# A change to a kernel

A Trainium2 kernel in Tile for eight cores. Each change is traced through the code before it is run; then its result is given, and at the end why.

## The inputs

From the reference program:

~~~python
kernel_name = 'mk_xattn_ffn_d1_seqx_r4_385b17'
~~~

The reference program's inputs, by name, type and shape, before any split over the cores:

~~~text
x: bfloat16 [8, 256, 256]
ctx_1024: bfloat16 [8, 256, 256]
L0_xattn_w_q: bfloat16 [256, 256]
L0_xattn_w_k: bfloat16 [256, 256]
L0_xattn_w_v: bfloat16 [256, 256]
L0_ffn_base_W: bfloat16 [256, 256]
L0_ffn_base_b: bfloat16 [256]
L0_ffn_disc_mu: bfloat16 [8, 256]
L0_ffn_disc_sigma: bfloat16 [8, 256]
L0_ffn_down_W: bfloat16 [8, 256, 64]
L0_ffn_down_b: bfloat16 [8, 64]
L0_ffn_up_W: bfloat16 [8, 64, 256]
L0_ffn_up_b: bfloat16 [8, 256]
L0_ffn_conv_W: bfloat16 [8, 256, 256]
L0_ffn_conv_b: bfloat16 [8, 256]
~~~

## The kernel

This version passes the check below.

~~~python
import concourse.bass as bass
import concourse.tile as tile
from concourse import mybir
from concourse.kernels.custom_comms.operand import get_peer_info
from concourse.libnrt import PhysicalAddress
from contextlib import ExitStack
BF = mybir.dt.bfloat16
F32 = mybir.dt.float32
ACTF = mybir.ActivationFunctionType
ALU = mybir.AluOpType
AX = mybir.AxisListType
ET = mybir.EngineType
ALL = ("core_a", "core_b", "hbm")
EPS = 1e-5
def input_shard_spec():
    return {
        "x": (ALL, None, None),
        "ctx_1024": (ALL, None, None),
        "L0_ffn_up_W": (ALL, None, None),
        "L0_ffn_up_b": (ALL, None),
        "L0_ffn_conv_W": (ALL, None, None),
        "L0_ffn_conv_b": (ALL, None),
    }
def kernel(tc, ins, outs):
    nc = tc.nc
    out = outs[0]
    ins = {k: a[tuple(slice(None) for _ in a.shape)] for k, a in ins.items()}
    x, ctx = ins["x"], ins["ctx_1024"]
    wq, wk, wv = ins["L0_xattn_w_q"], ins["L0_xattn_w_k"], ins["L0_xattn_w_v"]
    bw, bb = ins["L0_ffn_base_W"], ins["L0_ffn_base_b"]
    mu, sg = ins["L0_ffn_disc_mu"], ins["L0_ffn_disc_sigma"]
    dw, db = ins["L0_ffn_down_W"], ins["L0_ffn_down_b"]
    uw, ub = ins["L0_ffn_up_W"], ins["L0_ffn_up_b"]
    cw, cb = ins["L0_ffn_conv_W"], ins["L0_ffn_conv_b"]
    with ExitStack() as es:
        sb = es.enter_context(tc.tile_pool(name="sb", bufs=1))
        ps = es.enter_context(tc.tile_pool(name="ps", bufs=1, space=bass.MemoryType.PSUM))
        V, A, G, PE, SP = nc.vector, nc.scalar, nc.gpsimd, nc.tensor, nc.sync
        def T(shape, dt, name):
            return sb.tile(shape, dt, name=name)
        cnt = [0]
        def P(dt, tag):
            cnt[0] += 1
            return ps.tile([128, 512 if dt == F32 else 1024], dt, name=f"p{cnt[0]}_{tag}", tag=tag, bufs=1)
        def v2(p, n=256):
            return p[:, : 2 * n].rearrange("p (c n) -> p c n", c=2)
        x_sb = T([128, 2, 256], BF, "x_sb")
        ctx_sb = T([128, 2, 256], BF, "ctx_sb")
        wk_sb = T([128, 2, 256], BF, "wk_sb")
        wq_sb = T([128, 2, 256], BF, "wq_sb")
        wv_sb = T([128, 2, 256], BF, "wv_sb")
        bw_sb = T([128, 2, 256], BF, "bw_sb")
        cw_sb = T([128, 2, 256], BF, "cw_sb")
        uw_sb = T([128, 256], BF, "uw_sb")
        dw_sb = T([128, 2, 8, 64], BF, "dw_sb")
        mt_in = T([128, 256], BF, "mt_in")
        db_in = T([128, 128], BF, "db_in")
        b2_sb = T([128, 256], BF, "b2_sb")
        wt = T([128, 256], BF, "wt")
        ident = T([128, 128], BF, "ident")
        umask = T([128, 128], BF, "umask")
        onesf = T([128, 1], F32, "onesf")
        uwT = T([128, 2, 2, 64], BF, "uwT")
        halves = T([128, 2], F32, "halves")
        eps256 = T([128, 1], F32, "eps256")
        def rows(ap):
            return ap.rearrange("(c p) h -> p c h", p=128)
        def kdim(ap):
            return ap.rearrange("(p c) h -> p c h", c=2)
        with tc.manual_schedule(engines={ET.PE, ET.DVE, ET.Activation, ET.SP, ET.Pool}):
            V.memset(wt[:], 1.0)
            for t_ in (mt_in, db_in, b2_sb, uw_sb):
                V.memset(t_[:], 0.0)
            SP.dma_start(out=x_sb[:], in_=rows(x[0]))
            SP.dma_start(out=ctx_sb[:], in_=rows(ctx[0]))
            SP.dma_start(out=wk_sb[:], in_=kdim(wk))
            SP.dma_start(out=wq_sb[:], in_=kdim(wq))
            SP.dma_start(out=wv_sb[:], in_=kdim(wv))
            SP.dma_start(out=cw_sb[:], in_=rows(cw[0]))
            SP.dma_start(out=uw_sb[0:64, :], in_=uw[0])
            SP.dma_start(out=bw_sb[:], in_=rows(bw))
            for c in range(2):
                SP.dma_start(out=dw_sb[:, c], in_=dw.rearrange("e (p c) r -> c p e r", c=2)[c])
            par = A.partition_id() & 1
            A.preload_act_table_set("natural_log_exp_and_others")
            G.affine_select(
                out=ident[:], in_=wt[:, :128], compare_op=ALU.is_equal, fill=0.0, base=0,
                pattern=[[-1, 128]], channel_multiplier=1,
            )
            G.dma_start(out=mt_in[0:8, :], in_=mu)
            G.dma_start(out=mt_in[8:16, :], in_=sg)
            G.dma_start(out=mt_in[16:17, :], in_=ub)
            G.dma_start(out=db_in[0:4, :], in_=db.rearrange("(a b) r -> a (b r)", b=2))
            G.dma_start(out=b2_sb[0:1, :], in_=cb)
            G.dma_start(out=b2_sb[1:2, :], in_=bb.unsqueeze(0))
            V.memset(umask[:], 0.0)
            G.affine_select(
                out=umask[:], in_=umask[:], compare_op=ALU.is_ge, fill=-1e30, base=0,
                pattern=[[-1, 128]], channel_multiplier=1,
            )
            V.memset(onesf[:], 1.0)
            V.memset(eps256[:], EPS * 256)
            b_all = T([128, 8, 256], BF, "b_all")
            V.memset(halves[:], 0.0)
            V.memset(halves[0:64, 0:1], 1.0)
            V.memset(halves[64:128, 1:2], 1.0)
            V.memset(b_all[:], 0.0)
            warm = P(F32, "u0")
            def fill(n, w=None):
                w = warm if w is None else w
                for _ in range(n):
                    PE.matmul(w[:, :256], wt[:, :128], wt[:], start=True, stop=True)
            fill(10)
            st1 = T([128, 2, 6], F32, "st1")
            mv1 = T([128, 2, 2], F32, "mv1")
            xm = T([128, 1], F32, "xm")
            junk = T([128, 256], BF, "junk")
            xc = T([128, 2, 256], BF, "xc")
            A.activation(junk[:], x_sb[:, 1, :], ACTF.Copy, scale=1.0 / 256, accum_out=xm[:])
            V.bn_stats(st1[:, 0, :], x_sb[:, 0, :])
            V.bn_aggr(mv1[:, 0, :], st1[:, 0, :])
            V.tensor_scalar(out=xc[:, 1, :], in0=x_sb[:, 1, :], scalar1=xm[:], scalar2=None, op0=ALU.subtract)
            V.tensor_scalar(out=xc[:, 0, :], in0=x_sb[:, 0, :], scalar1=mv1[:, 0, 0:1], scalar2=None, op0=ALU.subtract)
            def tr(pt, src, rc):
                for c in range(2):
                    PE.transpose(
                        pt[:, c, rc * 128 : rc * 128 + 128],
                        src.rearrange("t (p c) -> t c p", c=2)[:, c, :],
                        ident[:],
                    )
            pc = [P(BF, "tp0"), P(BF, "sc0")]
            for c in range(2):
                for t in range(2):
                    PE.transpose(
                        pc[c][:, t * 128 : (t + 1) * 128],
                        ctx_sb[:, t, :].rearrange("t (p c) -> t c p", c=2)[:, c, :], ident[:],
                    )
            ctxT = T([128, 2, 256], BF, "ctxT")
            A.copy(ctxT[:, 0, :], pc[0][:, :256])
            V.tensor_copy(ctxT[:, 1, :], pc[1][:, :256])
            px = v2(P(BF, "tp1"))
            for t in (1, 0):
                tr(px, xc[:, t, :], t)
            xT = T([128, 2, 256], BF, "xT")
            V.tensor_copy(xT[:], px)
            V.bn_stats(st1[:, 1, :], x_sb[:, 1, :])
            V.bn_aggr(mv1[:, 1, :], st1[:, 1, :])
            pk = [P(F32, "mm0"), P(F32, "mm1")]
            kT = T([128, 2, 256], BF, "kT")
            for mc in range(2):
                for c in range(2):
                    PE.matmul(
                        pk[mc][:, :256], wk_sb[:, c, mc * 128 : (mc + 1) * 128], ctxT[:, c, :],
                        start=c == 0, stop=c == 1,
                    )
            A.copy(kT[:, 0, :], pk[0][:, :256])
            V.tensor_copy(kT[:, 1, :], pk[1][:, :256])
            qT = T([128, 2, 256], BF, "qT")
            ln1 = T([128, 2], F32, "ln1")
            rs1 = T([128, 2], F32, "rs1")
            for t in (0, 1):
                tt = slice(t * 128, (t + 1) * 128)
                pq = [P(F32, "sc0" if t else "u0"), P(F32, "sc1" if t else "u1")]
                for mc in range(2):
                    for c in range(2):
                        PE.matmul(
                            pq[mc][:, :128], wq_sb[:, c, mc * 128 : (mc + 1) * 128], xT[:, c, tt],
                            start=c == 0, stop=c == 1,
                        )
                for mc in range(2):
                    (V.tensor_copy if t else A.copy)(qT[:, mc, tt], pq[mc][:, :128])
            A.activation(ln1[:], mv1[:, :, 1], ACTF.Ln, bias=eps256[:], scale=256.0)
            A.activation(rs1[:], ln1[:], ACTF.Exp, scale=-0.5)
            pcw = v2(P(BF, "tp0"))
            for t in range(2):
                tr(pcw, cw_sb[:, t, :], t)
            cwT = T([128, 2, 256], BF, "cwT")
            A.copy(cwT[:], pcw)
            pu = v2(P(BF, "tp1"), 128)
            tr(pu, uw_sb[:], 0)
            A.copy(uwT[:], pu[:, :, :64].unsqueeze(2).to_broadcast([128, 2, 2, 64]))
            bwT = T([128, 2, 256], BF, "bwT")
            sc = [None, None]
            for t in (0, 1):
                n = 128 * (t + 1)
                s = P(F32, f"mm{t}")
                sc[t] = s
                if t:
                    for c in range(2):
                        PE.matmul(s[:, :128], qT[:, c, 128:], kT[:, c, :128], start=c == 0, stop=c == 1)
                PE.matmul(s[:, n - 128 : n], ident[:], umask[:], start=True, stop=False)
                for c in range(2):
                    PE.matmul(
                        s[:, n - 128 : n], qT[:, c, t * 128 : (t + 1) * 128], kT[:, c, n - 128 : n],
                        start=False, stop=c == 1,
                    )
            pv = v2(P(F32, "u1"))
            for mc in range(2):
                for c in range(2):
                    PE.matmul(
                        pv[:, mc, :], ctxT[:, c, mc * 128 : (mc + 1) * 128], wv_sb[:, c, :],
                        start=c == 0, stop=c == 1,
                    )
            pmisc = P(BF, "sc0")
            pm_ = pmisc[:, :256].rearrange("p (c r) -> p c r", c=2)
            pdb = pmisc[:, 256:384]
            tr(pm_, mt_in[:], 0)
            PE.transpose(pdb, db_in[:], ident[:])
            pdb = pdb[:, 0:4]
            v = T([128, 2, 256], BF, "v")
            ubT = T([128, 2], BF, "ubT")
            pmz = P(F32, "sc1")
            pbi = pmz[:, 256:]
            for c in range(2):
                PE.matmul(
                    pmz[:, :256], uwT[:, c].rearrange("p a r -> p (a r)"), cwT[:, c, :],
                    start=c == 0, stop=c == 1,
                )
            pbw = v2(P(BF, "tp0"))
            for t in range(2):
                tr(pbw, bw_sb[:, t, :], t)
            nm = T([128, 2], F32, "nm")
            nm2 = T([128, 2], F32, "nm2")
            rsum = T([128, 2], F32, "rsum")
            rinv = T([128, 2], F32, "rinv")
            erq = T([128, 2], F32, "erq")
            pr = T([128, 2, 256], BF, "pr")
            xr = T([128, 2, 256], BF, "xr")
            pT = T([128, 3, 128], BF, "pT")
            mtT = T([128, 2, 17], F32, "mtT")
            dbT = T([128, 4], F32, "dbT")
            mz = T([128, 256], BF, "mz")
            mb = T([1, 256], BF, "mb")
            for t in (0, 1):
                n = 128 * (t + 1)
                c1 = slice(t, t + 1)
                V.tensor_reduce(nm[:, c1], sc[t][:, :n], axis=AX.X, op=ALU.max, negate=True)
                V.tensor_mul(nm2[:, c1], nm[:, c1], rs1[:, c1])
                A.activation(
                    pr[:, t, :n], sc[t][:, :n], ACTF.Exp, bias=nm2[:, c1], scale=rs1[:, c1],
                    accum_out=rsum[:, c1],
                )
                if t == 0:
                    A.copy(ubT[:], pm_[:, :, 16])
            V.tensor_copy(v[:, 0, :], pv[:, 0, :])
            A.copy(v[:, 1, :], pv[:, 1, :])
            pp = [P(BF, "mm0"), P(BF, "tp1")]
            u = [P(F32, "u0"), P(F32, "u1")]
            def ptr(t):
                for s in range(t + 1):
                    PE.transpose(pp[t][:, s * 128 : (s + 1) * 128], pr[:, t, s * 128 : (s + 1) * 128], ident[:])
                V.tensor_copy(
                    pT[:, t : 2 * t + 1, :], pp[t][:, : 128 * (t + 1)].rearrange("p (s n) -> p s n", n=128)
                )
            def xrs(t):
                V.tensor_scalar(
                    out=xr[:, t, :], in0=x_sb[:, t, :], scalar1=rsum[:, t : t + 1], scalar2=None, op0=ALU.mult
                )
            def xrmm(t):
                PE.matmul(u[t][:, :256], ident[:], xr[:, t, :], start=True, stop=False)
            def pvmm(t):
                for s in range(t + 1):
                    PE.matmul(u[t][:, :256], pT[:, t + s, :], v[:, s, :], start=False, stop=s == t)
            xrs(0)
            ptr(0)
            PE.matmul(pbi[:, :256], wt[:, :128], b2_sb[:], start=True, stop=False)
            for c in range(2):
                PE.matmul(
                    pbi[:, :256], ubT[:, c : c + 1].to_broadcast([128, 128]), cwT[:, c, :],
                    start=False, stop=c == 1,
                )
            xrmm(0)
            xrs(1)
            ptr(1)
            pvmm(0)
            A.activation(mz[:], pmz[:, :256], ACTF.Copy, scale=halves[:, bass.ds(par, 1)])
            A.copy(mb[:], pbi[:1, :256])
            A.copy(mtT[:], pm_[:, :, :17])
            A.copy(dbT[:], pdb)
            xrmm(1)
            m_all = T([128, 8, 256], BF, "m_all")
            with tc.collective(replica_groups=[list(range(8))], shared_outs=[m_all[:], b_all[:1]], sems=2) as cc:
                rm, rb = cc.sems
                im = cc.remote_dma_broadcast_einops(m_all[:], mz[:], remote_sem=rm, repeat="R p f -> S p R f")
                ib = cc.remote_dma_broadcast_einops(b_all[:1], mb[:], remote_sem=rb, repeat="R p f -> S p R f")
                cc.wait_inc(rm, im, acquire=[m_all[:]])
                cc.wait_inc(rb, ib, acquire=[b_all[:1]])
            tb = T([128, 3, 2, 8], F32, "tb")
            sq = T([128, 2, 8], F32, "sq")
            iv = T([128, 2, 8], F32, "iv")
            mui = T([128, 2, 8], F32, "mui")
            st2 = T([128, 2, 6], F32, "st2")
            mv2 = T([128, 2, 2], F32, "mv2")
            ln2 = T([128, 2], F32, "ln2")
            rs2 = T([128, 2], F32, "rs2")
            z = T([128, 2, 256], BF, "z")
            zq = T([128, 2, 256], BF, "zq")
            zT = T([128, 2, 256], BF, "zT")
            x1 = T([128, 2, 256], F32, "x1")
            pl = P(F32, "sc1")[:1, :8]
            pz = [v2(P(BF, "sc0"), 128), v2(P(BF, "tp1"), 128)]
            fl = P(F32, "mm0")
            V.bn_stats(st2[:, 0, :], u[0][:, :256])
            pvmm(1)
            fill(9, fl)
            V.tensor_mul(sq[:], mtT[:, :, 8:16], mtT[:, :, 8:16])
            V.scalar_tensor_tensor(
                out=erq[:], in0=rsum[:], scalar=EPS, in1=rsum[:], op0=ALU.mult, op1=ALU.mult
            )
            V.bn_aggr(mv2[:, 0, :], st2[:, 0, :])
            V.bn_stats(st2[:, 1, :], u[1][:, :256])
            V.bn_aggr(mv2[:, 1, :], st2[:, 1, :])
            V.reciprocal(iv[:], sq[:])
            G.tensor_mul(mui[:], mtT[:, :, 0:8], iv[:])
            G.tensor_mul(tb[:, 2], mui[:], mtT[:, :, 0:8])
            G.tensor_single_scalar(tb[:, 2], tb[:, 2], -256.0, op=ALU.mult)
            G.tensor_single_scalar(tb[:, 0], mui[:], 2.0, op=ALU.mult)
            G.tensor_single_scalar(tb[:, 1], iv[:], -1.0, op=ALU.mult)
            for t in (0, 1):
                c1 = slice(t, t + 1)
                A.activation(ln2[:, c1], mv2[:, t, 1:2], ACTF.Ln, bias=erq[:, c1])
                A.activation(rs2[:, c1], ln2[:, c1], ACTF.Exp, scale=-0.5)
            for t in (0, 1):
                V.tensor_scalar(
                    out=z[:, t, :], in0=u[t][:, :256], scalar1=mv2[:, t, 0:1], scalar2=rs2[:, t : t + 1],
                    op0=ALU.subtract, op1=ALU.mult,
                )
            A.activation(zq[:, 0, :], z[:, 0, :], ACTF.Square)
            V.tensor_mul(zq[:, 1, :], z[:, 1, :], z[:, 1, :])
            V.reciprocal(rinv[:], rsum[:])
            for t in (0, 1):
                tr(pz[t], z[:, t, :], 0)
                A.copy(zT[:, :, t * 128 : (t + 1) * 128], pz[t])
                if t == 0:
                    for w in (m_all, b_all):
                        PE.matmul(fl[:, :1], wt[:, :128], w[:, 0, :1], start=True, stop=True)
            h = T([128, 4, 256], BF, "h")
            ph = [P(F32, g) for g in ("mm1", "mm0", "tp1")]
            py = [None, None]
            def base(t, tag):
                py[t] = P(F32, tag)
                for c in range(2):
                    PE.matmul(
                        py[t][:, :256], zT[:, c, t * 128 : (t + 1) * 128], bwT[:, c, :],
                        start=c == 0, stop=False,
                    )
            def down(a, t):
                tt = slice(t * 128, (t + 1) * 128)
                for c in range(2):
                    PE.matmul(
                        ph[a][:, tt],
                        dw_sb[:, c].rearrange("p e r -> p (e r)")[:, 128 * a : 128 * a + 128],
                        zT[:, c, tt], start=c == 0, stop=c == 1,
                    )
            def relu(a, eng):
                if eng is A:
                    A.activation(h[:, a, :], ph[a][:, :256], ACTF.Relu, bias=dbT[:, a : a + 1])
                else:
                    V.tensor_scalar(
                        out=h[:, a, :], in0=ph[a][:, :256], scalar1=dbT[:, a : a + 1], scalar2=0.0,
                        op0=ALU.add, op1=ALU.max,
                    )
            down(0, 0)
            pst = P(F32, "sc0")[:, :4].rearrange("p (s c) -> p s c", s=2)
            for c in range(2):
                for si, src in ((0, z), (1, zq)):
                    for t in (0, 1):
                        PE.matmul(
                            pst[:, si, c : c + 1],
                            src[:, t, :].rearrange("t (p c) -> t c p", c=2)[:, c, :],
                            wt[:, :1], start=t == 0, stop=t == 1,
                        )
            S = T([128, 2, 2], F32, "S")
            V.tensor_copy(S[:], pst)
            V.tensor_scalar(out=x1[:, 0, :], in0=u[0][:, :256], scalar1=rinv[:, 0:1], scalar2=None, op0=ALU.mult)
            A.copy(bwT[:], pbw)
            down(1, 0)
            down(0, 1)
            ph.append(P(F32, "sc0"))
            relu(0, A)
            for c in range(2):
                PE.matmul(pl, onesf[:], tb[:, 2, c, :], start=c == 0, stop=False)
            for c in range(2):
                for si in range(2):
                    PE.matmul(
                        pl, S[:, si, c : c + 1], tb[:, si, c, :], start=False, stop=(c == 1 and si == 1)
                    )
            for a_ in range(1, 4):
                if a_ >= 2:
                    down(a_, 0)
                down(a_, 1)
                if a_ < 3:
                    relu(a_, A)
            mx8 = T([1, 8], F32, "mx8")
            ix8 = T([1, 8], mybir.dt.uint32, "ix8")
            V.max(mx8[:], pl)
            V.max_index(ix8[:], mx8[:], pl)
            relu(3, V)
            base(0, "u0")
            A.activation(x1[:, 1, :], u[1][:, :256], ACTF.Copy, scale=rinv[:, 1:2])
            base(1, "tp0")
            e = PE.value_load(ix8[0:1, 0:1]) & 7
            o_sb = T([128, 2, 256], BF, "o_sb")
            for t in (0, 1):
                PE.matmul(
                    py[t][:, :256], wt[:, :128], b_all[:, bass.ds(e, 1), :], start=False, stop=False
                )
            for t in (0, 1):
                PE.matmul(
                    py[t][:, :256],
                    h[:].rearrange("p a n -> p (a n)")[:, bass.ds((e & 6) * 128 + t * 128, 128)],
                    m_all[:, bass.ds(e, 1), :],
                    start=False, stop=True,
                )
            for t in (0, 1):
                V.tensor_add(o_sb[:, t, :], py[t][:, :256], x1[:, t, :])
        gath = T([128, 8, 2, 256], BF, "gath")
        pieces = [(t, p) for t in (0, 1) for p in (0, 64)]
        with tc.collective(
            replica_groups=[list(range(8))], shared_outs=[gath[:]], sems=len(pieces)
        ) as cc:
            sems = cc.sems
            for arm in tc.SwitchCoreId([ET.Pool, ET.SP]):
                r = arm.logical % 8
                root = arm.logical - r
                def addr(lg):
                    return next(
                        PhysicalAddress(arm.pa.node_id, arm.pa.rid, p)
                        for p in range(8)
                        if PhysicalAddress(arm.pa.node_id, arm.pa.rid, p).to_logical() == lg
                    )
                if r:
                    info = get_peer_info(arm.pa, addr(root))
                    for i, (t, p) in enumerate(pieces):
                        cc.remote_dma(
                            gath[p : p + 64, r, t, :], o_sb[p : p + 64, t, :], remote_sem=sems[i],
                            pid=info.peer_pid, routing_id=info.peer_routing_id,
                            dma_engine_mask=info.peer_dma_mask,
                        )
                else:
                    total = 0
                    for q in range(1, 8):
                        total += bin(get_peer_info(addr(root + q), arm.pa).peer_dma_mask & 0xFFFF).count("1")
                    cc.wait_entry_barrier(synchronizes=[gath[:]])
                    for t in (0, 1):
                        SP.dma_start(out=out[0, t * 128 : (t + 1) * 128, :], in_=o_sb[:, t, :])
                    for i, (t, p) in enumerate(pieces):
                        cc.wait_inc(sems[i], total, acquire=[gath[p : p + 64, :, t, :]])
                        SP.dma_start(
                            out=out[1:8, t * 128 + p : t * 128 + p + 64, :].rearrange("q p d -> p q d"),
                            in_=gath[p : p + 64, 1:8, t, :],
                        )
~~~

## The check

Each version is built for the chip and then run in the instruction-level simulator with its race detector on. The run must end, and the outputs must be finite and agree with the reference within bounds. A version can fail by a data race, a semaphore race, a deadlock, NaN or inf, wrong values, a read of memory that it has not written, or a refusal by the build. The simulator fills memory that was never written with NaN and refuses most reads of bytes that still belong to an earlier tile. Tile gives a tile its slot at its first write; tiles of one tag take their slots in the order in which the code first writes them, while other ready work may be reordered; a deadlock over slots is found when the kernel is built. The race detector takes semaphore waits and drains, with what follows from them, as order. Queue order serves between TensorE's matmuls and transposes, except in the row-tile case below; on another engine it does not order a compute instruction's write after an earlier compute instruction's read, whatever the distance. It also counts as data races, when nothing orders them, two engines on one PSUM bank and 32-partition quadrant, reads included; two matmuls from different row tiles of one tiling mode into one bank and quadrant; and two Pool instructions in which different Q7 cores both read or both write the same 16 partitions, the cores being counted from each operand's start partition. A wait on an engine's compute instruction covers its earlier compute instructions. Most reads of SBUF or PSUM bytes last written under another tensor's name are refused, padding included.

## Change 1, to the kernel above

~~~diff
--- before.py
+++ after.py
@@ -208,7 +208,7 @@
             PE.transpose(pdb, db_in[:], ident[:])
             pdb = pdb[:, 0:4]
             v = T([128, 2, 256], BF, "v")
-            ubT = T([128, 2], BF, "ubT")
+            mtT = T([128, 2, 17], BF, "mtT")
             pmz = P(F32, "sc1")
             pbi = pmz[:, 256:]
             for c in range(2):
@@ -227,7 +227,6 @@
             pr = T([128, 2, 256], BF, "pr")
             xr = T([128, 2, 256], BF, "xr")
             pT = T([128, 3, 128], BF, "pT")
-            mtT = T([128, 2, 17], F32, "mtT")
             dbT = T([128, 4], F32, "dbT")
             mz = T([128, 256], BF, "mz")
             mb = T([1, 256], BF, "mb")
@@ -241,9 +240,14 @@
                     accum_out=rsum[:, c1],
                 )
                 if t == 0:
-                    A.copy(ubT[:], pm_[:, :, 16])
+                    A.copy(mtT[:], pm_[:, :, :17])
             V.tensor_copy(v[:, 0, :], pv[:, 0, :])
             A.copy(v[:, 1, :], pv[:, 1, :])
+            tb = T([128, 3, 2, 8], F32, "tb")
+            sq = T([128, 2, 8], F32, "sq")
+            iv = T([128, 2, 8], F32, "iv")
+            mui = T([128, 2, 8], F32, "mui")
+            G.tensor_mul(sq[:], mtT[:, :, 8:16], mtT[:, :, 8:16])
             pp = [P(BF, "mm0"), P(BF, "tp1")]
             u = [P(F32, "u0"), P(F32, "u1")]
             def ptr(t):
@@ -266,16 +270,21 @@
             PE.matmul(pbi[:, :256], wt[:, :128], b2_sb[:], start=True, stop=False)
             for c in range(2):
                 PE.matmul(
-                    pbi[:, :256], ubT[:, c : c + 1].to_broadcast([128, 128]), cwT[:, c, :],
+                    pbi[:, :256], mtT[:, c, 16:17].to_broadcast([128, 128]), cwT[:, c, :],
                     start=False, stop=c == 1,
                 )
             xrmm(0)
             xrs(1)
+            V.reciprocal(iv[:], sq[:])
+            G.tensor_mul(mui[:], mtT[:, :, 0:8], iv[:])
+            G.tensor_mul(tb[:, 2], mui[:], mtT[:, :, 0:8])
+            G.tensor_single_scalar(tb[:, 2], tb[:, 2], -256.0, op=ALU.mult)
+            G.tensor_single_scalar(tb[:, 0], mui[:], 2.0, op=ALU.mult)
+            G.tensor_single_scalar(tb[:, 1], iv[:], -1.0, op=ALU.mult)
             ptr(1)
             pvmm(0)
             A.activation(mz[:], pmz[:, :256], ACTF.Copy, scale=halves[:, bass.ds(par, 1)])
             A.copy(mb[:], pbi[:1, :256])
-            A.copy(mtT[:], pm_[:, :, :17])
             A.copy(dbT[:], pdb)
             xrmm(1)
             m_all = T([128, 8, 256], BF, "m_all")
@@ -285,10 +294,6 @@
                 ib = cc.remote_dma_broadcast_einops(b_all[:1], mb[:], remote_sem=rb, repeat="R p f -> S p R f")
                 cc.wait_inc(rm, im, acquire=[m_all[:]])
                 cc.wait_inc(rb, ib, acquire=[b_all[:1]])
-            tb = T([128, 3, 2, 8], F32, "tb")
-            sq = T([128, 2, 8], F32, "sq")
-            iv = T([128, 2, 8], F32, "iv")
-            mui = T([128, 2, 8], F32, "mui")
             st2 = T([128, 2, 6], F32, "st2")
             mv2 = T([128, 2, 2], F32, "mv2")
             ln2 = T([128, 2], F32, "ln2")
@@ -302,20 +307,15 @@
             fl = P(F32, "mm0")
             V.bn_stats(st2[:, 0, :], u[0][:, :256])
             pvmm(1)
-            fill(9, fl)
-            V.tensor_mul(sq[:], mtT[:, :, 8:16], mtT[:, :, 8:16])
+            fill(10, fl)
+            for c in range(2):
+                PE.matmul(pl, onesf[:], tb[:, 2, c, :], start=c == 0, stop=False)
             V.scalar_tensor_tensor(
                 out=erq[:], in0=rsum[:], scalar=EPS, in1=rsum[:], op0=ALU.mult, op1=ALU.mult
             )
             V.bn_aggr(mv2[:, 0, :], st2[:, 0, :])
             V.bn_stats(st2[:, 1, :], u[1][:, :256])
             V.bn_aggr(mv2[:, 1, :], st2[:, 1, :])
-            V.reciprocal(iv[:], sq[:])
-            G.tensor_mul(mui[:], mtT[:, :, 0:8], iv[:])
-            G.tensor_mul(tb[:, 2], mui[:], mtT[:, :, 0:8])
-            G.tensor_single_scalar(tb[:, 2], tb[:, 2], -256.0, op=ALU.mult)
-            G.tensor_single_scalar(tb[:, 0], mui[:], 2.0, op=ALU.mult)
-            G.tensor_single_scalar(tb[:, 1], iv[:], -1.0, op=ALU.mult)
             for t in (0, 1):
                 c1 = slice(t, t + 1)
                 A.activation(ln2[:, c1], mv2[:, t, 1:2], ACTF.Ln, bias=erq[:, c1])
@@ -331,9 +331,6 @@
             for t in (0, 1):
                 tr(pz[t], z[:, t, :], 0)
                 A.copy(zT[:, :, t * 128 : (t + 1) * 128], pz[t])
-                if t == 0:
-                    for w in (m_all, b_all):
-                        PE.matmul(fl[:, :1], wt[:, :128], w[:, 0, :1], start=True, stop=True)
             h = T([128, 4, 256], BF, "h")
             ph = [P(F32, g) for g in ("mm1", "mm0", "tp1")]
             py = [None, None]
@@ -379,8 +376,6 @@
             ph.append(P(F32, "sc0"))
             relu(0, A)
             for c in range(2):
-                PE.matmul(pl, onesf[:], tb[:, 2, c, :], start=c == 0, stop=False)
-            for c in range(2):
                 for si in range(2):
                     PE.matmul(
                         pl, S[:, si, c : c + 1], tb[:, si, c, :], start=False, stop=(c == 1 and si == 1)
@@ -396,6 +391,8 @@
             V.max(mx8[:], pl)
             V.max_index(ix8[:], mx8[:], pl)
             relu(3, V)
+            for w in (m_all, b_all):
+                PE.matmul(fl[:, :1], wt[:, :128], w[:, 0, :1], start=True, stop=True)
             base(0, "u0")
             A.activation(x1[:, 1, :], u[1][:, :256], ACTF.Copy, scale=rinv[:, 1:2])
             base(1, "tp0")
~~~

### Trace

1. The diff, hunk by hunk.
 a. `ubT` (BF, 2 columns) goes; `mtT` becomes BF `[128, 2, 17]` and is declared earlier.
 b. The F32 `mtT` declaration goes.
 c. `A.copy(mtT[:], pm_[:, :, :17])` now runs at `t == 0` of the softmax loop, reading bank `sc0`. `tb`, `sq`, `iv`, `mui` are declared there, and `sq` moves from Vector to Pool.
 d. The bias matmul takes `mtT[:, c, 16:17]`; the reciprocal and five Pool operations move up between `xrs(1)` and `ptr(1)`; the late `mtT` copy goes.
 e. The later declarations of the four tiles go.
 f. `fill(9, fl)` becomes `fill(10, fl)`, and the two `pl` matmuls with `onesf` move up to follow it (tag `sc1`). The old chain of Vector and Pool operations goes.
 g. The two matmuls into `fl` that touch `m_all` and `b_all` leave the `pz` loop.
 h. The `pl` matmuls leave their old place after `relu(0, A)`.
 i. The two matmuls into `fl` reappear after `relu(3, V)`, before `base(0, "u0")`.

2. Hunks a to c: who writes `mtT` before it is read? `tr(pm_, mt_in[:], 0)` fills both 128-column halves of `pm_`, and the copy takes columns 0 to 16 of each half. Columns 0–7 are mu, 8–15 sigma, 16 the up bias, matching rows 0:8, 8:16 and 16:17 of `mt_in`. All 34 elements per partition are written before any reader. `pmisc` is a BF tile, so a BF copy rounds nothing further. ScalarE may read PSUM, and the output is in SBUF.

3. Is `G.tensor_mul(sq[:], ...)` legal on Pool? Its operands are `mtT` and `sq`, both in SBUF; the Trainium skill (PSUM) bars Pool only from PSUM. The inputs are BF and the output F32. Every partition works on its own lane, so each Q7 core reads only the partitions it owns. The operand shapes are `[128, 2, 8]` throughout.

4. Hunk d: the moved chain. `V.reciprocal(iv[:], sq[:])` needs `sq` from Pool, which needs the Scalar copy from the `t == 0` trip. Does any of these wait on later work? The copy waits on `pm_`, which PE wrote before the loop. Pool reaches `sq` after its `affine_select` and DMA issues, none of which needs Vector's later work. Vector reaches `reciprocal` after `xrs(1)`, which needs `rsum` from the second Exp; that Exp needs nothing from `iv`. No cycle arises. `tb[:, 2]` is written, then scaled in place by Pool on the same partitions, with the dependency tracked by Tile.
 The bias matmul: `mtT[:, c, 16:17].to_broadcast([128, 128])` gives a 128 by 128 stationary operand of BF with step 0, against BF `cwT`. This is the shape `ubT[:, c : c + 1]` gave. It closes.

5. Hunk f: does `pl` get its bank? The order of tiles tagged `sc1` is `pq[1]` at `t == 1`, `pmz`, `pl`. The last readers of `pmz` are `A.activation(mz[:], pmz[:, :256], ...)` and `A.copy(mb[:], pbi[:1, :256])`, both ahead of the collective in program order. `pl`'s first write after `fill(10, fl)` then waits only on those. PE has to wait for `tb[:, 2]` from Pool, which step 4 showed to be independent of PE's later work.

6. Does the accumulation in `pl` survive the longer opening? The group starts with `start=c == 0`, is followed by the `c == 1` matmul, and ends with the four `S` matmuls carrying `start=False`. By the Trainium skill (PSUM) a start flag clears bits over its whole 2 KiB bank and quadrants only. Matmuls issued between use `sc0`, `tp1`, `mm1` and `mm0`, which are other banks; no tile tagged `sc1` follows `pl`. The sum holds its six terms, and the fp32 operands are as before.

7. Hunks g and i: which tile owns bank `mm0` when the moved matmuls run? The lines are
 `fl = P(F32, "mm0")`, first written by `fill(10, fl)`;
 `ph = [P(F32, g) for g in ("mm1", "mm0", "tp1")]`, so `ph[1]` is a second tile of tag `mm0`;
 `down(1, 0)`, the first write of `ph[1]`;
 and, after `relu(3, V)`, `PE.matmul(fl[:, :1], wt[:, :128], w[:, 0, :1], start=True, stop=True)`.
 `P` passes `bufs=1`, so the tag has one slot.

8. By hand for tag `mm0`: `pk[0]`, `sc[0]`, `pp[0]`, then `fl`, then `ph[1]`. `fl` takes the slot at the first of the ten fills. Earlier, the last accesses of `fl` came in the `t == 0` trip of the `pz` loop, before `down(0, 0)`; the slot was free once those completed, and `down(1, 0)` could take it.
 Now two accesses of `fl`, at `w = m_all` and `w = b_all`, come after `relu(3, V)`. Its release depends on all its accessors, so it can come only after these.

9. What does PE do? Its order is `fill(10, fl)`, the two `pl` matmuls, the `pz` transposes, `down(0, 0)`, the `pst` matmuls, `down(1, 0)`, `down(0, 1)`, the `pl` matmuls, the rest of `down`, then the two `fl` matmuls. `down(1, 0)` needs the slot of `mm0`, which is held by `fl`; `fl` is released after matmuls that stand behind `down(1, 0)` on the same PE stream.

10. Can the order be turned around to break this? The block is under `tc.manual_schedule(engines={ET.PE, ...})`, which names PE, so the PE order is the written one. Even without it, tiles of one tag are first written in code order, and moving the two `fl` matmuls ahead of `down(1, 0)` would be a reordering of the manual order. `ph[1]` cannot go elsewhere, as its tag has one slot. So `ph[1]` waits for `fl`'s release, and `fl`'s release waits for an instruction behind `ph[1]`'s first write.

11. Might it surface instead as a write into another tile's bytes? That would need `ph[1]` to receive the slot while `fl` is live, which the release rule forbids; the cycle is met first, at the build. The remaining consumer, `relu(1, A)` reading `ph[1]`, never comes up.

12. The remaining place: `m_all` and `b_all` are acquired by `cc.wait_inc`, and their real readers stand after the moved matmuls, so the purpose of the move is sound; only its destination tile is stale.

13. Weighing. Precision, Pool legality, the `pl` group and the reciprocal chain all close. The slot cycle on `mm0` between `fl` and `ph[1]` is certain on every schedule and is found while the kernel is built. The forecast is a deadlock over slots.

Verdict before the run: it deadlocks (chance of passing: 3 in 100).

### Result

The version deadlocked.

~~~text
concourse.bass_interp.DeadlockException: Deadlock detected!
Tile p28_mm0_374 (needed by I-391, InstMatmult from kernel.py::347) is waiting for a slot of tag 'mm0' of pool 'ps' (bufs=1); all of that tag's slots are held by p26_mm0_337.
If the tiles on a line above must be live at the same time, raise bufs= for their tag or give some of them another tag.
Core 0, ins I-392, InstMatmult from kernel.py::347 deadlocked waiting for instruction I-391, InstMatmult from kernel.py::347 to start in instruction I-392
Core 0, ins I-393, InstMatmult from kernel.py::347 deadlocked waiting for instruction I-392, InstMatmult from kernel.py::347 to start in instruction I-393
Core 0, ins I-396, InstActivation from kernel.py::354 deadlocked waiting for instruction I-394, InstMatmult from kernel.py::347 to complete in instruction I-396
Core 0, ins I-397, InstMatmult from kernel.py::380 deadlocked waiting for instruction I-394, InstMatmult from kernel.py::347 to start in instruction I-397
Core 0, ins I-398, InstMatmult from kernel.py::380 deadlocked waiting for instruction I-397, InstMatmult from kernel.py::380 to start in instruction I-398
Core 0, ins I-399, InstMatmult from kernel.py::380 deadlocked waiting for instruction I-398, InstMatmult from kernel.py::380 to start in instruction I-399
Core 0, ins I-401, InstMatmult from kernel.py::347 deadlocked waiting for instruction I-400, InstMatmult from kernels/tile
~~~

## Trying a fix

Steps 8 to 10 found this: p28_mm0_374 is `ph[1]`, I-391 is the first matmul of `down(1, 0)`, and the holder p26_mm0_337 is `fl`. The two late matmuls need a fresh `mm0` tile, free after `relu(1, A)`; this keeps their new place.

~~~diff
--- before.py
+++ after.py
@@ -392,4 +392,5 @@
             V.max_index(ix8[:], mx8[:], pl)
             relu(3, V)
+            fl = P(F32, "mm0")
             for w in (m_all, b_all):
                 PE.matmul(fl[:, :1], wt[:, :128], w[:, 0, :1], start=True, stop=True)
~~~

The old `fl` is now last used by `fill(10, fl)`, so `ph[1]` can take `mm0`. The new `fl` waits only for `relu(1, A)`, whose input `ph[1]` PE wrote earlier, and no later tile uses `mm0`. The bank count stays eight. The remaining risk is a second fault in the moved `tb` chain or in the early opening of `pl`, which the deadlock would have hidden; both traced clean. Chance of passing: 91 in 100.

The patched version passed the check.

The run confirms that a fresh `mm0` tile ends the cycle and that no second fault was hidden; the patched version was not run on a chip. "The new `fl` waits only for `relu(1, A)`" holds of the slot; its first matmul also waits for `m_all`. The patch cures the fault and gives up no part of the change. Writing to `ph[1][:, :1]`, live there and already read, would serve too.

## Why change 1 failed

A tile's slot is released only after all its accessors, and with one slot the next tile of that tag cannot be written before that. The rule comes from the language's slot release; the message states that the slot is held.

In the passing kernel the two touches stand in the `pz` loop under `if t == 0`, before `down(0, 0)`, so `fl` is finished before `ph[1]` needs the slot.

On a chip. The build stops while the instructions are being ordered, so no program exists and nothing reaches a chip.

The trace in hindsight. The forecast was right. Steps 8 and 9 decided it, by listing the owners of `mm0` and setting `down(1, 0)` ahead of the moved `fl` matmuls. Step 10's "Even without it" and step 13's "certain on every schedule" go too far: the two `fl` matmuls are not first writes of a tile, so without the manual schedule they could as ready work be moved ahead of `down(1, 0)`; the cycle rests on the written PE order. The doubts about values closed in steps 2 to 6 were not tested by the failing build, which stopped before the simulator. The patched version keeps the Pool chain, the BF `mtT` and the early `pl` pair, so its pass supports those closings in the simulator, though none was tested alone.

To carry over. When any access of a tile, a read included, is moved later, check that no later tile of the same tag needs that tile's slot for a first write on which the moved access must wait. With one slot per tag this is already the next tile of the tag.
